# Layer loop of the fused graph layers: placement of the segment-row prefetch on the sync queue, and the form of the activation engine's wait for prefetched rows

A Trainium2 kernel in raw Bass, reviewed for correctness before it was run.

## The reference

~~~python
import numpy as np
import jax
import jax.numpy as jnp
def _softmax(x, axis=-1):
    return jax.nn.softmax(x, axis=axis)
def _gelu(x):
    return jax.nn.gelu(x, approximate=True)
def _silu(x):
    return jax.nn.silu(x)
def _sigmoid(x):
    return jax.nn.sigmoid(x)
def _layernorm(x, axis=-1, eps=1e-05):
    m = jnp.mean(x, axis=axis, keepdims=True)
    v = jnp.var(x, axis=axis, keepdims=True)
    return (x - m) / jnp.sqrt(v + eps)
def _scatter_add(tgt, idx, src, axis=0):
    return tgt.at[idx].add(src)
def _segment_sum(src, seg, n):
    return jax.ops.segment_sum(src, seg, n)
kernel_name = 'mk_gnn_resnorm_d2_gnn_r64_b9f274'
def setup_inputs(seed: int=0):
    np.random.seed(seed)
    _w = jnp.asarray
    def _rec_inputs():
        import jax
        import jax.numpy as jnp
        _gk = jax.random.key(seed)
        x = -0.0003713 + 1 * jax.random.normal(jax.random.fold_in(_gk, 1), (100000, 128), jnp.float32)
        src = jax.random.randint(jax.random.fold_in(_gk, 2), (25000,), 0, 100000, jnp.int32)
        dst = jax.random.randint(jax.random.fold_in(_gk, 3), (25000,), 0, 100000, jnp.int32)
        _o = jnp.argsort(dst, stable=True)
        src = src[_o]
        dst = dst[_o]
        edge_attr_3 = -3.57403e-05 + 0.999761 * jax.random.normal(jax.random.fold_in(_gk, 12), (25000, 3), jnp.float32)
        return (x, src, dst, edge_attr_3)
    x, src, dst, edge_attr_3 = _rec_inputs()
    def _L0_gnn_setup():
        import jax, jax.numpy as jnp
        import numpy as np
        N_NODES = 100000
        N_EDGES = 25000
        IN_FEAT = 128
        INTER = 128
        OUT_FEAT = 128
        key = jax.random.key(seed)
        k_h, k_w, k_s, k_d, k_w1, k_w2 = jax.random.split(key, 6)
        h = jax.random.normal(k_h, (N_NODES, IN_FEAT), dtype=jnp.float32)
        w = jax.random.normal(k_w, (N_EDGES, 3), dtype=jnp.float32)
        src = jax.random.randint(k_s, (N_EDGES,), 0, N_NODES, dtype=jnp.int32)
        dst = jax.random.randint(k_d, (N_EDGES,), 0, N_NODES, dtype=jnp.int32)
        W1 = jax.random.normal(k_w1, (INTER, IN_FEAT + 3), dtype=jnp.float32) * jnp.sqrt(2.0 / (INTER + IN_FEAT + 3))
        b1 = jnp.zeros((INTER,), dtype=jnp.float32)
        W2 = jax.random.normal(k_w2, (OUT_FEAT, IN_FEAT + INTER), dtype=jnp.float32) * jnp.sqrt(2.0 / (OUT_FEAT + IN_FEAT + INTER))
        return {'h': h, 'w': w, 'src': src, 'dst': dst, 'W1': W1, 'b1': b1, 'W2': W2}
    _L0_gnn_all = _L0_gnn_setup()
    _L0_gnn_in = {k: v for k, v in _L0_gnn_all.items() if k in ('W1', 'b1', 'W2')}
    del _L0_gnn_all
    def _L1_gnn_setup():
        import jax, jax.numpy as jnp
        import numpy as np
        N_NODES = 50000
        N_EDGES = 10000
        D = 128
        L = 3
        def _transformer_conv(x, src, dst, Wq, bq, Wk, bk, Wv, bv, Ws, bs):
            n = x.shape[0]
            d = Wq.shape[1]
            q = x @ Wq + bq
            k = x @ Wk + bk
            v = x @ Wv + bv
            skip = x @ Ws + bs
            logits = jnp.sum(q[dst] * k[src], axis=-1) * (1.0 / jnp.sqrt(jnp.asarray(d, x.dtype)))
            m = jax.ops.segment_max(logits, dst, num_segments=n)
            e = jnp.exp(logits - m[dst])
            z = jax.ops.segment_sum(e, dst, num_segments=n)
            alpha = e / jnp.maximum(z[dst], 1e-16)
            agg = jax.ops.segment_sum(alpha[:, None] * v[src], dst, num_segments=n)
            return agg + skip
        key = jax.random.key(seed)
        ks = jax.random.split(key, 10)
        s = 1.0 / np.sqrt(D)
        inp = {'x': jax.random.normal(ks[0], (N_NODES, D), dtype=jnp.float32), 'edge_index': jax.random.randint(ks[1], (2, N_EDGES), 0, N_NODES, dtype=jnp.int32), 'Wq': jax.random.normal(ks[2], (L, D, D), dtype=jnp.float32) * s, 'bq': jax.random.normal(ks[3], (L, D), dtype=jnp.float32) * 0.02, 'Wk': jax.random.normal(ks[4], (L, D, D), dtype=jnp.float32) * s, 'bk': jax.random.normal(ks[5], (L, D), dtype=jnp.float32) * 0.02, 'Wv': jax.random.normal(ks[6], (L, D, D), dtype=jnp.float32) * s, 'bv': jax.random.normal(ks[7], (L, D), dtype=jnp.float32) * 0.02, 'Ws': jax.random.normal(ks[8], (L, D, D), dtype=jnp.float32) * s, 'bs': jax.random.normal(ks[9], (L, D), dtype=jnp.float32) * 0.02}
        return inp
    _L1_gnn_all = _L1_gnn_setup()
    _L1_gnn_in = {k: v for k, v in _L1_gnn_all.items() if k in ('Wq', 'bq', 'Wk', 'bk', 'Wv', 'bv', 'Ws', 'bs')}
    del _L1_gnn_all
    return {'x': x, 'src': src, 'dst': dst, 'edge_attr_3': edge_attr_3, 'L0_gnn_W1': _L0_gnn_in['W1'], 'L0_gnn_b1': _L0_gnn_in['b1'], 'L0_gnn_W2': _L0_gnn_in['W2'], 'L1_gnn_Wq': _L1_gnn_in['Wq'], 'L1_gnn_bq': _L1_gnn_in['bq'], 'L1_gnn_Wk': _L1_gnn_in['Wk'], 'L1_gnn_bk': _L1_gnn_in['bk'], 'L1_gnn_Wv': _L1_gnn_in['Wv'], 'L1_gnn_bv': _L1_gnn_in['bv'], 'L1_gnn_Ws': _L1_gnn_in['Ws'], 'L1_gnn_bs': _L1_gnn_in['bs']}
def reference(x, src, dst, edge_attr_3, L0_gnn_W1, L0_gnn_b1, L0_gnn_W2, L1_gnn_Wq, L1_gnn_bq, L1_gnn_Wk, L1_gnn_bk, L1_gnn_Wv, L1_gnn_bv, L1_gnn_Ws, L1_gnn_bs):
    import jax
    import jax.numpy as jnp
    def _L0_gnn_ref(h, w, src, dst, W1, b1, W2):
        import jax, jax.numpy as jnp
        import numpy as np
        N_NODES = 100000
        N_EDGES = 25000
        IN_FEAT = 128
        INTER = 128
        OUT_FEAT = 128
        m = jnp.concatenate([h[src], w], axis=1)
        tmp = jax.nn.relu(m @ W1.T + b1)
        h_N = jax.ops.segment_sum(tmp, dst, num_segments=N_NODES)
        h_total = jnp.concatenate([h, h_N], axis=1)
        return jax.nn.relu(h_total @ W2.T)
    def _L1_gnn_ref(x, edge_index, Wq, bq, Wk, bk, Wv, bv, Ws, bs):
        import jax, jax.numpy as jnp
        import numpy as np
        N_NODES = 50000
        N_EDGES = 10000
        D = 128
        L = 3
        def _transformer_conv(x, src, dst, Wq, bq, Wk, bk, Wv, bv, Ws, bs):
            n = x.shape[0]
            d = Wq.shape[1]
            q = x @ Wq + bq
            k = x @ Wk + bk
            v = x @ Wv + bv
            skip = x @ Ws + bs
            logits = jnp.sum(q[dst] * k[src], axis=-1) * (1.0 / jnp.sqrt(jnp.asarray(d, x.dtype)))
            m = jax.ops.segment_max(logits, dst, num_segments=n)
            e = jnp.exp(logits - m[dst])
            z = jax.ops.segment_sum(e, dst, num_segments=n)
            alpha = e / jnp.maximum(z[dst], 1e-16)
            agg = jax.ops.segment_sum(alpha[:, None] * v[src], dst, num_segments=n)
            return agg + skip
        src = edge_index[0]
        dst = edge_index[1]
        n_layers = Wq.shape[0]
        h = x
        for l in range(n_layers):
            h = _transformer_conv(h, src, dst, Wq[l], bq[l], Wk[l], bk[l], Wv[l], bv[l], Ws[l], bs[l])
            if l < n_layers - 1:
                h = jax.nn.relu(h)
        return h
    edge_index = jnp.stack([src, dst])
    x = _layernorm(x + _L0_gnn_ref(x, edge_attr_3, src, dst, L0_gnn_W1, L0_gnn_b1, L0_gnn_W2), axis=-1)
    x = _layernorm(x + _L1_gnn_ref(x, edge_index, L1_gnn_Wq, L1_gnn_bq, L1_gnn_Wk, L1_gnn_bk, L1_gnn_Wv, L1_gnn_bv, L1_gnn_Ws, L1_gnn_bs), axis=-1)
    return x
_drawn_inputs = setup_inputs
def setup_inputs(seed=0):
    import zlib
    import numpy as np
    out = dict(_drawn_inputs(seed))
    spreads = {'L0_gnn_b1': (0.0, 0.571)}
    factors = {'edge_attr_3': 2.867, 'L1_gnn_bq': 64.0, 'L1_gnn_bk': 64.0, 'L1_gnn_bv': 6.316}
    for name, (base, spread) in spreads.items():
        noise = np.random.default_rng([zlib.crc32(name.encode()), seed]).standard_normal(out[name].shape)
        drawn = base * np.exp(spread * noise) if base else spread * noise
        out[name] = jnp.asarray(drawn.astype(out[name].dtype))
    for name, factor in factors.items():
        out[name] = (out[name] * factor).astype(out[name].dtype)
    return out
~~~

## The kernel before

This version passed the check below.

Parts that the change does not touch are left out, as marked.

~~~python
import numpy as np
import concourse.bass as bass
from concourse import mybir
from concourse.alu_op_type import AluOpType as ALU
from contextlib import ExitStack
FP32 = mybir.dt.float32
BF16 = mybir.dt.bfloat16
I32 = mybir.dt.int32
U8 = mybir.dt.uint8
ACT = mybir.ActivationFunctionType
N_NODES, N_EDGES, D = 100000, 25000, 128
P = 128
J = 4
T = P * J
NT = -(-N_EDGES // T)
NC = NT * J
NS = NC * P
HC = NC // 2
LAYERS = 3
DENSE_TILES = -(-N_NODES // T)
UNROLL = 4
FIRST = -UNROLL
SPLIT = 96
SKIP_AT = LAYERS * (D + 1)
LAST_AT = SKIP_AT + LAYERS * D
NBIAS = LAST_AT + D
ATTRS = 4
TERMS = 9 * ATTRS
ROWS = 96
BIG = 1.0e30
EPS = 1e-5
SKIP = 1.0e6
def iterations_end(last):
    return UNROLL * -(-(NT + last + 1) // UNROLL)
SRC_LAST, DST_LAST, A_LAST, B_LAST = 7, 7, 4, 7
SRC_NODES = FIRST
DST_NODES = SRC_NODES + iterations_end(SRC_LAST) - FIRST
FIX = 3
GROUPS = (8, 8, 8, 8, 8, 5, 4)
NG = len(GROUPS)
GROUP_FIRST = [sum(GROUPS[:g]) for g in range(NG + 1)]
GC = J * max(GROUPS)
MASKS = 7
LAG = max(GROUPS) + 6
LAYER_END = [NT + LAG + 3] * (LAYERS - 1) + [NT + 6]
NODE_EVERY = [4] * (LAYERS - 1) + [1]
def layer_nodes(l):
    return [i for i in range(FIRST, LAYER_END[l]) if i % NODE_EVERY[l] == 0]
LAYER_NODES = [DST_NODES + iterations_end(DST_LAST) - FIRST + sum(len(layer_nodes(k)) for k in range(l)) for l in range(LAYERS)]
# ... lines 50 to 52 left out
def gnn_program(nc, x, xsrc_idx, xdst_idx, slot_ids, dst_pad, wT, w1a, w1b, w2a, w2b,
                wqT, wkT, bq, wv, bv, ws, bs, bs_col, which_part, out):
    ctx = ExitStack()
    with ctx:
        def sb(name, shape, dt=FP32):
            return ctx.enter_context(nc.sbuf_tensor(name, shape, dt))
        def pb(name, shape=(P, 512), dt=FP32):
            return ctx.enter_context(nc.psum_tensor(name, list(shape), dt))
        def sem(name):
            return ctx.enter_context(nc.semaphore(name))
        U = [nc.dram_tensor(f"u{l}", (2 * NS, D), FP32).ap() for l in range(LAYERS)]
        msg_d = nc.dram_tensor("msg_d", (NS, D), FP32).ap()
        hs_d = nc.dram_tensor("hs_d", (NS, D), FP32).ap()
        map_d = nc.dram_tensor("map_d", (N_NODES, 1), FP32).ap()
        found_d = nc.dram_tensor("found_d", (NT, P, J), FP32).ap()
        srcslot_d = nc.dram_tensor("srcslot_d", (NT, P, J), I32).ap()
        scat_d = nc.dram_tensor("scat_d", (NT, P, J), I32).ap()
        attr_d = nc.dram_tensor("attr_d", (3 * ATTRS, NS), BF16).ap()
        seg_d = nc.dram_tensor("seg_d", (NC, 2 * P), U8).ap()
        lanes_d = nc.dram_tensor("lanes_d", (NC, MASKS * P), FP32).ap()
        link_d = nc.dram_tensor("link_d", (3, 2 * NC), FP32).ap()
        cross_d = nc.dram_tensor("cross_d", (1, 2 * NC), FP32).ap()
        tail_d = nc.dram_tensor("tail_d", (1, NS), BF16).ap()
        fix_d = [nc.dram_tensor(f"fix_d{l}", (FIX, NC * (D + 1)), BF16).ap() for l in range(LAYERS)]
# ... lines 77 to 125 left out
        def phase(name, shape, dt=FP32):
            return shared.enter_context(nc.sbuf_tensor(name, shape, dt))
# ... lines 128 to 182 left out
        NODE_STEPS, OUT_STEPS = 6, 4
        Z_STEP, Y_STEP, X1_STEP = 1, 2, 5
        block = ctx.enter_context(nc.Block())
        def pipeline(eng, step, last, nodes_from=None, every=1, nodes_until=None, back=10, flat=False):
            end, block = iterations_end(last), UNROLL * every
            def node_at(i):
                if nodes_from is None or i % every or (nodes_until is not None and i >= nodes_until):
                    return None
                return nodes_from + (i - FIRST) // every
            def stages(i):
                edge = [0 <= i - s < NT for s in range(-2, back + 1)]
                n = node_at(i - i % every)
                return edge + [n is not None and 0 <= n - s < DENSE_TILES for s in range(-3, 11)]
            def run(i, known, turn=0):
                n = node_at(known)
# ... lines 198 to 207 left out
            while i < end:
                blocks = 0
                while i + block * (blocks + 1) <= end and all(
                        stages(k) == stages(i) for k in range(i + block * blocks, i + block * (blocks + 1))):
                    blocks += 1
# ... lines 213 to 223 left out
        def after(eng, chain, n):
            if not (isinstance(n, int) and n <= 0):
                eng.wait_ge(chain, n)
        def count(base, t, k=1):
# ... lines 228 to 230 left out
        def node_slots(ring, u):
            return 16 * len(range(u, DENSE_TILES, ring))
        def in_slot(ring, u, phases, by=16):
            return by * phases * len(range(u, NT, ring))
        def bias_rows(at, n, copies):
# ... lines 236 to 248 left out
        def node_store(sp, i, u, on):
            if on(9):
                t, k = i - 9, (u - 9) % 2
                sp.wait_ge(act_out, count(0, t))
                if isinstance(t, int) and t == DENSE_TILES - 1:
                    sp.wait_ge(o_out[1 - k], node_slots(2, 1 - k))
                sp.dma_start(rows_of(out, node_row(t)), ob[:, k]).then_inc(o_out[k], 16)
        def node_pe(pe, i, u, on, y_bank=1):
# ... lines 257 to 266 left out
            def h3():
                if on(6):
                    t, k = i - 6, (u - 6) % 2
                    pe.wait_ge(act_h2T, count(0, t))
                    pe.wait_ge(act_x1T, count(0, min(i - 4, DENSE_TILES - 1) if isinstance(i, int) else i - 4))
                    if on(7) and not on(4):
                        pe.wait_ge(dve_node, step_at(i - 1, Z_STEP if y_bank == 1 else 2))
                    nc.tensor.matmul(bank[2][:, :].rearrange("p (j f) -> p j f", j=J), parts[:, :],
# ... lines 275 to 279 left out
            def y():
                if on(1):
                    t, k = i - 1, (u - 1) % 2
                    pe.wait_ge(act_xT, count(0, t))
                    if on(6) and y_bank == 1:
                        pe.wait_ge(act_h2T, count(0, i - 6))
                    elif on(2):
# ... lines 287 to 293 left out
            if on(4):
                t, k = i - 4, u % 2
                pe.wait_ge(act_x1T, count(0, t))
                pe.wait_ge(act_xT, count(0, min(i, DENSE_TILES - 1) if isinstance(i, int) else i))
                if on(5) and not on(0):
                    pe.wait_ge(act_h1T, count(0, t - 1))
                nc.tensor.matmul(bank[0][:, :], ws_s[:, 0, :], x1T[:, k, :], start=True, stop=True).then_inc(pe_h1, 1)
# ... lines 301 to 310 left out
            if on(5):
                t, k = i - 5, (u - 5) % 2
                pe.wait_ge(act_h1T, count(0, t))
                pe.wait_ge(dve_node, step_at(min(i, DENSE_TILES) if isinstance(i, int) else i, Y_STEP))
                if on(6) and (y_bank != 1 or not on(1)):
                    pe.wait_ge(act_h2T, count(0, t - 1))
                nc.tensor.matmul(bank[1][:, :], ws_s[:, 1, :], h1T[:, k, :], start=True, stop=True).then_inc(pe_h2, 1)
# ... lines 318 to 464 left out
        seg_in = [sem(f"seg_in{k}") for k in range(4)]
        hr_in = [sem(f"hr_in{k}") for k in range(3)]
        fix_in = [sem(f"fix_in{k}") for k in range(2)]
        s_cols, s_fixd, s_fixout, s_fixbias, s_segout = (sem(n) for n in ("s_cols", "s_fixd", "s_fixout", "s_fixbias", "s_segout"))
# ... lines 469 to 506 left out
        prep_end = [(attr_io, 32), (terms_clear, 2), (parts_ready, 2), (s_w, 176), (consts_ready, 2), (s_scout, 16), (s_mapset, 16),
                    (masks_ready, 1)]
        src_end = ([(q[k], in_slot(2, k, 1)) for q in S_out for k in range(2)]
                   + [(m_out[k], in_slot(4, k, 1, 64)) for k in range(4)] + [(s_lanes, 176)])
        dst_end = [(q[k], in_slot(2, k, 1)) for q in (e1_out, f_out) for k in range(2)] + [(act_hT, NT)]
        def layer_end(l):
            done = [(ah_out[k], in_slot(4, k, l + 1)) for k in range(4)] + [(a_v, NT * (l + 1)), (soft_dve, 6 * NG * (l + 1))]
            if l == LAYERS - 1:
                return done + node_end
            return (done + [(e1_out[k], in_slot(2, k, l + 2)) for k in range(2)]
                    + [(b_v[1], 4 * NT * (l + 1)), (relu_ready, NT * (l + 1))])
        def layer_steps(l, step):
# ... lines 519 to 536 left out
        def carry(dve, t, k, segs, j, ps, chain, at, weight=None, linked=None):
            after(dve, chain, at + j)
            before = g1T[:, k, j * P - 1:j * P] if j else g1T[:, 1 - k, T - 1:T]
            if isinstance(t, int) and t == 0 and j == 0:
                before = zcol[:, :]
            if weight is not None:
# ... lines 543 to 548 left out
        def group_weight(t, j):
            return carry_w[:, GROUP_FIRST.index(t):GROUP_FIRST.index(t) + 1] if t and j == 0 and t in GROUP_FIRST else None
        def chunk_major(shift):
            return bass.AP(dst_pad.tensor, shift, [[P, HC], [HC * P, 2], [1, P]])
# ... lines 553 to 561 left out
        def _(sp):
# ... lines 563 to 632 left out
            def dst_step(i, u, on, node):
# ... lines 634 to 649 left out
                    if not isinstance(t, int) or t >= 4:
                        sp.wait_ge(t_v[1], count(0, t - 4, 4))
                        settle(sp)
                    sp.dma_start(seg[:, k], seg_rows(t)).then_inc(seg_in[k], 16)
                if on(2):
                    t, k, k4 = i - 2, u % 2, (u - 2) % 4
                    sp.wait_ge(tg_in[k4], slot_count(0, t, k4, 4, 128))
                    settle(sp)
                    sp.dma_start(found_d[bass.ds(t, 1)].rearrange("o p j -> p (o j)"), found[:, k, :]).then_inc(
                        f_out[k], 16)
                if on(7):
                    t, k = i - 7, (u - 7) % 2
                    sp.wait_ge(edge_ready, count(0, t))
                    settle(sp)
                    sp.dma_start(edge_rows(U[0], t), e1[:, k]).then_inc(e1_out[k], 16)
                if isinstance(i, int) and i == NT + 3:
                    wait_all(sp, [(f_out[k], in_slot(2, k, 1)) for k in range(2)])
                    sp.dma_start(logit_c[:, :].rearrange("p (t j) -> p t j", j=J),
                                 found_d.rearrange("t p j -> p t j")).then_inc(s_fd, 16)
                if isinstance(i, int) and i == NT + 5:
                    sp.wait_ge(s_fc, 3)
                    sp.dma_start(srcslot_d.rearrange("t p j -> p t j"),
                                 idx_all[:, :].rearrange("p (t j) -> p t j", j=J)).then_inc(s_fo, 16)
                node_store(sp, *node)
            pipeline(sp, dst_step, DST_LAST, DST_NODES)
            wait_all(sp, dst_end)
            sp.wait_ge(s_fo, 16)
            def slots_in(t, k):
                sp.dma_start(gi[:, k, :], srcslot_d[bass.ds(t, 1)].rearrange("o p j -> p (o j)")).then_inc(gi_in[k], 16)
            for l in range(LAYERS):
                slots_in(0, 0)
                slots_in(1, 1)
                sp.wait_ge(terms_clear, 4)
                sp.dma_start(fixes[0:FIX].rearrange("p k (j f) -> p (k j) f", j=J),
                             biases[0:SPLIT:32, l * (D + 1):(l + 1) * (D + 1)].unsqueeze(1).broadcast_to([FIX, 2 * J, D + 1])
                             ).then_inc(s_fixbias, 16)
                sp.wait_ge(s_fixd, 2 * (l + 1))
                for n in range(FIX):
                    sp.dma_start(bass.AP(fix_d[l].tensor, n * NC * (D + 1), [[D + 1, HC], [HC * (D + 1), 2], [1, D + 1]]),
                                 fixparts[:, n]).then_inc(s_fixout, 16)
                sp.wait_ge(s_fixout, 16 * FIX * (l + 1))
                def layer_step(i, on, node, l=l):
                    b0, fused = l * NT, l < LAYERS - 1
                    node_load(sp, *node)
                    if on(-2):
                        t, k = i + 2, (i + 2) % 4
                        if t >= 4:
                            sp.wait_ge(ag_in[k], slot_count(in_slot(4, k, l, 64), t - 4, k, 4, 64))
                        if t >= 2:
                            slots_in(t, k)
                    if on(0):
                        t, k = i, i % 2
                        if t >= 2:
                            sp.wait_ge(a_e, count(b0, t - 2))
                        sp.dma_start(ends[FIX:2 * FIX, k, :], tail_d[:, t * T:(t + 1) * T].broadcast_to([FIX, T])).then_inc(
                            fix_in[k], 16)
                        sp.dma_start(fixes[FIX:2 * FIX, k, :], fix_d[l][:, t * J * (D + 1):(t + 1) * J * (D + 1)]).then_inc(
                            fix_in[k], 16)
                    if on(2):
                        t, k = i - 2, (i - 2) % 4
                        sp.wait_ge(ag_in[k], slot_count(in_slot(4, k, l, 64), t, k, 4, 64))
                        sp.dma_start(edge_rows(hs_d, t), er[:, k, :, 0:D]).then_inc(ah_out[k], 16)
                    g = group_of(i, 2)
                    if g is not None:
                        c, n = chunks_of(g)
                        if l or g:
                            sp.wait_ge(soft_dve, soft_count(l, g, 0, 6))
                        sp.dma_start(lanes[0:n].rearrange("c m e -> c (m e)"), lanes_d[c:c + n, :]).then_inc(lanes_in, 16)
                        sp.dma_start(links[:, :, 1:2 * n + 1], link_d[:, 2 * c:2 * (c + n)].unsqueeze(0)).then_inc(lanes_in, 16)
                    if fused and on(LAG - 3):
                        t = i - LAG + 3
                        sp.wait_ge(ah_out[t % 4], slot_count(in_slot(4, t % 4, l), t, t % 4, 4))
                        if t >= 3:
                            sp.wait_ge(b_e[0], count(b0, t - 3))
                        sp.dma_start(hr[:, t % 3], edge_rows(hs_d, t)).then_inc(hr_in[t % 3], 16)
                    if fused and on(LAG - 2):
                        t = i - LAG + 2
                        if t >= 4:
                            sp.wait_ge(b_v[1], count(4 * b0, t - 4, 4))
                        sp.dma_start(bseg[:, t % 4], seg_rows(t)).then_inc(seg_in[t % 4], 16)
                    if fused and on(LAG + 2):
                        t = i - LAG - 2
                        sp.wait_ge(b_rows, count(b0, t))
                        sp.dma_start(edge_rows(U[l + 1], t), e1[:, t % 2]).then_inc(e1_out[t % 2], 16)
                    node_store(sp, *node)
                layer_steps(l, layer_step)
                wait_all(sp, layer_end(l))
            def out_step(i, u, on, node):
                l = LAYERS - 1
                b0 = l * NT
                if on(-1):
                    t, k = i + 1, (i + 1) % 4
                    if t >= 4:
                        sp.wait_ge(b_e[0], count(b0, t - 4))
                    sp.dma_start(er[:, k, :, 0:D], edge_rows(hs_d, t)).then_inc(rows_in[k], 16)
                    if t >= 4:
                        sp.wait_ge(b_v[1], count(4 * b0, t - 4, 4))
                    sp.dma_start(bseg[:, k], seg_rows(t)).then_inc(seg_in[k], 16)
                if on(0):
                    t, k = i, i % 4
                    if t >= 4:
                        sp.wait_ge(b_z, count(0, t - 4))
                    sp.dma_start(skipr[:, k], edge_rows(U[0], t)).then_inc(skip_in[k], 16)
            pipeline(sp, out_step, B_LAST, flat=True)
            wait_all(sp, [(s_fin[k], in_slot(2, k, 1, 64)) for k in range(2)])
        @block.gpsimd
        def _(gp):
            gp.memset(ident[:, :], 0.0).then_inc(s_id, 1)
            gp.wait_ge(s_id, 1)
            gp.affine_select(out=ident[:, :], in_=ident[:, :], compare_op=ALU.not_equal, fill=1.0, base=0,
                             pattern=[[-1, P]], channel_multiplier=1).then_inc(s_id, 1)
            gp.memset(one[:, :], 1.0).then_inc(s_id, 1)
            gp.memset(zcol[:, :], 0.0).then_inc(s_id, 1)
            gp.memset(er[:, :, :, :], 1.0).then_inc(s_id, 1)
            gp.wait_ge(s_id, 5)
            wait_all(gp, prep_end)
            def src_step(i, u, on, node):
                if on(-1):
                    t, k = i + 1, (u + 1) % 4
                    gp.wait_ge(i_in[k], slot_count(0, t, k, 4, 48))
                    if not isinstance(t, int) or t >= 4:
                        gp.wait_ge(s_e[0], count(0, t - 4))
                        gp.wait_ge(s_v[0], (t - 4) * 5 + 1)
                        settle(gp)
                    for j in range(J):
                        gp.indirect_dma_start(er[:, k, j, 0:D], None, x, bass.IndirectOffsetOnAxis(gi[:, k, j:j + 1], 0)
                                              ).then_inc(g_in[k], 16)
                    for j in range(J):
                        gp.indirect_dma_start(map_d, bass.IndirectOffsetOnAxis(gm[:, k, j:j + 1], 0), slotv[:, k, j:j + 1],
                                              None, bounds_check=N_NODES - 1, oob_is_err=False).then_inc(m_out[k], 16)
            pipeline(gp, src_step, SRC_LAST, SRC_NODES)
            wait_all(gp, src_end)
            def dst_step(i, u, on, node):
                if on(1):
                    t, k = i - 1, (u - 1) % 4
                    k2 = (u - 1) % 2
                    gp.wait_ge(gi_in[k], slot_count(0, t, k, 4, 32))
                    if not isinstance(t, int) or t >= 4:
                        gp.wait_ge(t_e[0], count(0, t - 4))
                        gp.wait_ge(t_v[2], (t - 4) * 5 + 1)
                    if not isinstance(t, int) or t >= 2:
                        gp.wait_ge(f_out[k2], slot_count(0, t - 2, k2, 2))
                        settle(gp)
                    for j in range(J):
                        gp.indirect_dma_start(er[:, k, j, 0:D], None, x, bass.IndirectOffsetOnAxis(gi[:, k, j:j + 1], 0)
                                              ).then_inc(tg_in[k], 16)
                        gp.indirect_dma_start(found[:, k2, j:j + 1], None, map_d,
                                              bass.IndirectOffsetOnAxis(gm[:, k, j:j + 1], 0)).then_inc(tg_in[k], 16)
            pipeline(gp, dst_step, DST_LAST, DST_NODES)
            wait_all(gp, dst_end)
            gp.wait_ge(s_fo, 16)
            for l in range(LAYERS):
                def a_step(i, u, on, node, l=l):
                    if on(0):
                        t, k = i, u % 4
                        gp.wait_ge(gi_in[k], slot_count(in_slot(4, k, 1, 32) + in_slot(4, k, l), t, k, 4))
                        if not isinstance(t, int) or t >= 4:
                            gp.wait_ge(a_v, count(l * NT, t - 4))
                            gp.wait_ge(ah_out[k], slot_count(in_slot(4, k, l), t - 4, k, 4))
                            settle(gp)
                        for j in range(J):
# ... lines 811 to 824 left out
            pipeline(gp, out_step, B_LAST)
            wait_all(gp, [(s_fin[k], in_slot(2, k, 1, 64)) for k in range(2)])
        @block.tensor
        def _(pe):
# ... lines 829 to 843 left out
            def src_step(i, u, on, node):
# ... lines 845 to 892 left out
                if on(5):
                    t, k = i - 5, (u - 5) % 2
                    pe.wait_ge(s_a[3], count(0, t))
                    pe.wait_ge(s_a[0], count(0, min(i, NT - 1) if isinstance(i, int) else i))
                    if on(6) and not on(0):
                        pe.wait_ge(s_a[4], count(0, t - 1))
                    for j in range(J):
                        mm = nc.tensor.transpose(bank[3][:, j * P:(j + 1) * P], g1T[:, k, j * P:(j + 1) * P], ident[:, :])
                    mm.then_inc(s_e[5], 1)
                    pe.wait_ge(s_a[1], count(0, min(i - 1, NT - 1) if isinstance(i, int) else i - 1))
                    if on(6) and not on(1):
                        pe.wait_ge(s_a[5], count(0, t - 1))
                    nc.tensor.matmul(bank[4][:, :], ws_s[:, 1, :], g1T[:, k, :], start=True, stop=True).then_inc(s_e[6], 1)
                if on(6):
                    t, k = i - 6, u % 2
                    pe.wait_ge(s_a[5], count(0, t))
                    pe.wait_ge(s_v[0], (min(i - 1, NT - 1) if isinstance(i, int) else i - 1) * 5 + 1)
                    if on(7) and not on(1):
                        pe.wait_ge(s_a[6], count(0, t - 1))
                    for j in range(J):
# ... lines 913 to 957 left out
            for l in range(LAYERS):
# ... lines 959 to 965 left out
                def layer_step(i, on, node, l=l, b0=b0):
                    fused = l < LAYERS - 1
                    g = group_of(i, 3)
                    if g is not None:
# ... lines 970 to 991 left out
                    if on(2):
                        t, k = i - 2, i % 2
                        pe.wait_ge(fix_in[k], slot_count(in_slot(2, k, l, 32), t, k, 2, 32))
                        if t:
                            pe.wait_ge(a_v, count(b0, t - 1))
# ... lines 997 to 1003 left out
                        mm.then_inc(a_e, 1)
                    if fused and on(LAG + 1):
                        t = i - LAG - 1
                        if t:
                            pe.wait_ge(b_rows, count(b0, t - 1))
                        nc.tensor.matmul(bank[6][:, :], ws_s[:, l, :], hT[:, t * T:(t + 1) * T], start=True, stop=False)
                        pe.wait_ge(b_v[1], count(b0 * 4, t, 4))
                        nc.tensor.matmul(bank[6][:, :], wv_s[:, l, :], g1T[:, t % 2, :], start=False, stop=True).then_inc(b_e[1], 1)
                    if fused and on(LAG):
                        t = i - LAG
                        pe.wait_ge(b_scaled, count(b0, t))
                        pe.wait_ge(b_v[0], count(b0, t))
# ... lines 1016 to 1021 left out
                    node_pe(pe, *node)
                    if fused and on(LAG + 1):
                        t = i - LAG - 1
                        pe.wait_ge(relu_ready, count(b0, t))
                        for j in range(J):
# ... lines 1027 to 1064 left out
        def _(act):
# ... lines 1066 to 1114 left out
                    if on(6):
                        act.wait_ge(s_e[6], count(0, t - 2))
                    nc.scalar.activation(g1T[:, k, :], bank[7][:, :], ACT.Relu, bias=bscol_s[:, 0:1]).then_inc(s_a[3], 1)
                if on(5):
                    t, k = i - 5, (u - 5) % 2
                    act.wait_ge(s_e[5], count(0, t))
                    if on(7):
                        act.wait_ge(S_out[2][k], slot_count(0, t - 2, k, 2))
                    nc.scalar.activation(r1[:, k], chunk_rows(bank[3][:, :]), ACT.Copy).then_inc(s_a[4], 1)
                    act.wait_ge(s_e[6], count(0, t))
                    if on(7):
                        act.wait_ge(s_e[7], count(0, t - 2))
                    nc.scalar.activation(g2T[:, k, :], bank[4][:, :], ACT.Relu, bias=bscol_s[:, 1:2]).then_inc(s_a[5], 1)
                if on(6):
                    t, k = i - 6, u % 2
                    act.wait_ge(s_e[7], count(0, t))
                    if on(8):
                        act.wait_ge(S_out[3][k], slot_count(0, t - 2, k, 2))
                    nc.scalar.activation(r2[:, k], chunk_rows(bank[5][:, :]), ACT.Copy).then_inc(s_a[6], 1)
            pipeline(act, src_step, SRC_LAST, SRC_NODES)
            wait_all(act, src_end)
            def dst_step(i, u, on, node):
                if on(2):
                    t, k = i - 2, u % 2
                    act.wait_ge(t_e[0], count(0, t))
                    if on(4):
                        act.wait_ge(t_e[2], count(0, t - 2))
                    nc.scalar.activation(eT[:, k, :], bank[3][:, :], ACT.Copy).then_inc(act_eT, 1)
                node_x(act, *node)
                if on(5):
                    act.wait_ge(t_v[2], (i - 4) * 5)
                    root(emv[:, (u - 5) % 2, :, 1], ers[:, :], edge_root)
                node_act(act, *node)
                if on(6):
                    t, k = i - 6, u % 2
                    act.wait_ge(t_v[2], (i - 5) * 5 + 4)
                    if on(8):
                        act.wait_ge(e1_out[k], slot_count(0, t - 2, k, 2))
                        act.wait_ge(t_e[3], count(0, t - 2))
                    edge_out(k, ey[:, (u - 6) % 4])
                if on(7):
                    t = i - 7
                    act.wait_ge(t_e[3], count(0, t))
                    nc.scalar.activation(hT[:, bass.ds(t * T, T)], bank[7][:, :], ACT.Copy).then_inc(act_hT, 1)
            pipeline(act, dst_step, DST_LAST, DST_NODES)
            wait_all(act, dst_end)
            for l in range(LAYERS):
                b0 = l * NT
                def layer_step(i, on, node, l=l, b0=b0):
                    fused = l < LAYERS - 1
                    if fused and on(LAG + 2):
                        t, k = i - LAG - 2, (i - LAG) % 2
                        act.wait_ge(b_e[2], count(b0, t))
                        if t >= 2:
                            act.wait_ge(e1_out[k], slot_count(in_slot(2, k, l + 1), t - 2, k, 2))
                        nc.scalar.activation(e1[:, k], chunk_rows(bank[6][:, :]), ACT.Copy).then_inc(b_rows, 1)
                    node_x(act, *node)
                    node_act(act, *node)
                    g = group_of(i, 3)
                    if g is not None:
                        c, n = chunks_of(g)
                        act.wait_ge(soft_dve, soft_count(l, g, 1, 6))
                        nc.scalar.activation(lane_e[0:n, :], lane_e[0:n, :], ACT.Exp).then_inc(soft_act, 1)
                    g = group_of(i, 4)
                    if g is not None:
                        c, n = chunks_of(g)
                        act.wait_ge(soft_dve, soft_count(l, g, 3, 6))
                        nc.scalar.activation(row_x[:, 0:2 * n + 1], row_x[:, 0:2 * n + 1], ACT.Exp).then_inc(soft_act, 1)
                    if fused and on(LAG + 1):
                        t = i - LAG - 1
                        act.wait_ge(b_e[1], count(b0, t))
                        nc.scalar.activation(hT[:, t * T:(t + 1) * T], bank[6][:, :], ACT.Relu,
                                             bias=bsv_s[:, l:l + 1]).then_inc(relu_ready, 1)
                    if fused and on(LAG - 1):
                        t = i - LAG + 1
                        act.wait_ge(hr_in[t % 3], slot_count(in_slot(3, t % 3, l), t, t % 3, 3))
                        act.wait_ge(soft_dve, soft_count(l, tile_group(t), 6, 6))
                        scale_rows(hr[:, t % 3], t)
                layer_steps(l, layer_step)
                wait_all(act, layer_end(l))
            def out_step(i, u, on, node):
                b0 = (LAYERS - 1) * NT
                if on(0):
                    t, k4 = i, i % 4
                    act.wait_ge(rows_in[k4], slot_count(in_slot(4, k4, 1), t, k4, 4))
                    scale_rows(er[:, k4], t)
                if on(4):
                    t, k = i - 4, u % 4
                    if not isinstance(t, int) or t >= 4:
                        act.wait_ge(s_fin[k % 2], slot_count(0, t - 4, k % 2, 2, 64))
                        settle(act)
                    act.dma_start(gi[:, k, :], scat_d[bass.ds(t, 1)].rearrange("o p j -> p (o j)")).then_inc(bi_in[k], 16)
                if on(5):
                    act.wait_ge(b_v[2], (i - 4) * OUT_STEPS)
                    root(emv[:, (u - 5) % 2, :, 1], ers[:, :], edge_root)
                if on(6):
                    t, k = i - 6, u % 2
                    act.wait_ge(b_v[2], (i - 5) * OUT_STEPS + 3)
                    if on(8):
                        act.wait_ge(s_fin[k], slot_count(0, t - 2, k, 2, 64))
                    edge_out(k, zr[:, (u - 6) % 4])
            pipeline(act, out_step, B_LAST, flat=True)
        @block.vector
        def _(dve):
            steps = [0]
            def link(op):
                steps[0] += 1
                op.then_inc(s_vl, 1)
                dve.wait_ge(s_vl, steps[0])
            nc.vector.memset(eps_s[:, :], EPS)
            nc.vector.memset(minus[:, :], -1.0).then_inc(consts_ready, 1)
            nc.vector.memset(w1b_s[:, :], 0.0).then_inc(terms_clear, 1)
            nc.vector.memset(wt[:, :, :], 0.0).then_inc(terms_clear, 1)
            dve.wait_ge(terms_clear, 2)
            link(nc.vector.memset(parts[:, :], 0.0))
            for k in range(0, SPLIT, 32):
                nc.vector.memset(parts[k:k + 1, :], 1.0)
            dve.wait_ge(s_w, 176)
            dve.wait_ge(consts_ready, 1)
            for l in range(LAYERS):
                op = nc.vector.tensor_scalar(bq_wide[:, l * SPLIT:(l + 1) * SPLIT], minus[:, 0:SPLIT], 0.0, bq_s[:, l:l + 1],
                                             ALU.mult, ALU.add)
            op.then_inc(consts_ready, 1)
            dve.wait_ge(s_seg, 64)
            link(nc.vector.tensor_tensor(va[:, :, :], di[:, :, :], dp[:, :, :], ALU.not_equal))
            link(nc.vector.tensor_tensor(last[:, :, :], di[:, :, :], dn[:, :, :], ALU.not_equal))
            link(nc.vector.tensor_scalar(notstart, va[:, :, :], -1.0, 1.0, ALU.mult, ALU.add))
            link(nc.vector.tensor_scalar(notlast, last[:, :, :], -1.0, 1.0, ALU.mult, ALU.add))
            link(nc.vector.tensor_scalar(nb, va[:, :, :], -BIG, None, ALU.mult))
            for k in range(2):
                link(nc.vector.tensor_tensor_scan(vb[:, k, :], va[:, k, :], va[:, k, :], 0.0, ALU.add, ALU.max))
            link(nc.vector.tensor_copy(ordb[:, :, :], vb[:, :, :]))
            link(nc.vector.tensor_scalar(firstb[:, :, :], vb[:, :, :], 0.0, None, ALU.is_equal))
            for k in range(2):
                link(nc.vector.tensor_tensor_scan(vc[:, k, ::-1], notlast[:, k, ::-1], notlast[:, k, ::-1], 1.0, ALU.mult, ALU.mult))
            link(nc.vector.tensor_copy(tailb[:, :, :], vc[:, :, :]))
            link(nc.vector.scalar_tensor_tensor(vd[:, :, :], notlast, SKIP, di[:, :, :], ALU.mult, ALU.add))
            nc.vector.tensor_tensor(bsv_s[:, :], bscol_s[:, :], bvcol_s[:, :], ALU.add).then_inc(ord_ready, 1)
            dve.wait_ge(s_wt, 1)
            for l in range(LAYERS):
                nc.vector.tensor_copy(a_s[:, l, :], bank[l][:, 0:D + 1])
                op = nc.vector.tensor_copy(bias_raw[:, l * (D + 1):(l + 1) * (D + 1)], bank[3 + l][0:SPLIT, 0:D + 1])
            op.then_inc(s_wt, 1)
            dve.wait_ge(s_b, 32)
            link(nc.vector.tensor_copy(bias_raw[:, LAST_AT:], bias_raw[:, LAST_AT - D:LAST_AT]))
            link(nc.vector.tensor_tensor(bias_raw[:, SKIP_AT:LAST_AT], bias_raw[:, SKIP_AT:LAST_AT],
                                         bias_rest[:, 0:LAYERS * D], ALU.add))
            link(nc.vector.tensor_copy(biases[:, :], bias_raw))
            link(nc.vector.tensor_tensor(bias_rest, bias_raw, biases[:, :], ALU.subtract))
            nc.vector.tensor_copy(biases[32:64, :], bias_rest[32:64, :])
            link(nc.vector.tensor_copy(biases[64:96, :], bias_rest[64:96, :]))
# ... lines 1266 to 1334 left out
            def dst_step(i, u, on, node):
# ... lines 1336 to 1368 left out
                edge_means(dve, 4, 1, i, u, on, chain, at)
                if isinstance(i, int) and i == NT + 4:
                    dve.wait_ge(s_fd, 16)
                    nc.vector.tensor_scalar(alpha_c[:, :], slot_all[:, :], float(NS + 1), None, ALU.add).then_inc(s_fc, 1)
# ... lines 1373 to 1384 left out
            for l in range(LAYERS):
# ... lines 1386 to 1398 left out
                def layer_step(i, on, node, l=l, b0=b0):
                    fused = l < LAYERS - 1
                    g = group_of(i, 6)
                    if g is not None:
# ... lines 1403 to 1405 left out
                        dve.wait_ge(soft_dve, soft_count(l, g, 6, 6))
                    if fused and on(LAG - 1):
                        t = i - LAG + 1
                        dve.wait_ge(seg_in[t % 4], slot_count(in_slot(4, t % 4, l + 1), t, t % 4, 4))
                        if t >= 2:
                            dve.wait_ge(b_e[0], count(b0, t - 2))
# ... lines 1412 to 1447 left out
                    if on(2):
                        t, k4 = i - 2, (i - 2) % 4
                        dve.wait_ge(ag_in[k4], slot_count(in_slot(4, k4, l, 64), t, k4, 4, 64))
                        dve.wait_ge(a_e, count(b0, t))
                        if t:
# ... lines 1453 to 1458 left out
                        op.then_inc(a_v, 1)
                    if fused and on(LAG):
                        t = i - LAG
                        dve.wait_ge(b_e[0], count(b0, t))
                        if t >= 2:
# ... lines 1464 to 1495 left out
            def out_step(i, u, on, node):
# ... lines 1497 to 1503 left out
                if on(0):
                    dve.wait_ge(seg_in[i % 4], slot_count(in_slot(4, i % 4, l + 1), i, i % 4, 4))
                    if on(2):
                        dve.wait_ge(b_e[0], count(b0, i - 2))
# ... lines 1508 to 1529 left out
def kernel(**inputs):
# ... lines 1531 to 1540 left out
    arrays = {
# ... lines 1542 to 1550 left out
        "w1b": _np.tile(_np.concatenate([get["L0_gnn_W1"][:, D:].T, get["L0_gnn_b1"][None, :]]), (9, 1)),
# ... lines 1552 to 1565 left out
    for name, a in arrays.items():
        a = _np.ascontiguousarray(a)
        given[f"in_{name}"] = a
        args[name] = nc.dram_tensor(f"in_{name}", a.shape, _mybir.dt.from_np(a.dtype), kind="ExternalInput").ap()
    args["out"] = nc.dram_tensor("out_rows", (N_NODES, D), _mybir.dt.float32, kind="ExternalOutput").ap()
# ... lines 1571 to 1573 left out
~~~

## The change

In the two fused layers the sync engine prefetches, for each edge tile, its `hs_d` rows into `hr` and its segment rows into `bseg`. The version issues both loads from the same stage, `LAG - 3`, so that the segment rows start one step earlier and have longer to land before the vector engine needs them at `LAG - 1`. The guard on reuse of the four `bseg` slots stays with the load. The scalar engine's wait on `hr_in` is written out as a closed formula for the three-slot ring.

~~~diff
--- before.py
+++ after.py
@@ -721,10 +721,8 @@
                         sp.wait_ge(ah_out[t % 4], slot_count(in_slot(4, t % 4, l), t, t % 4, 4))
                         if t >= 3:
                             sp.wait_ge(b_e[0], count(b0, t - 3))
                         sp.dma_start(hr[:, t % 3], edge_rows(hs_d, t)).then_inc(hr_in[t % 3], 16)
-                    if fused and on(LAG - 2):
-                        t = i - LAG + 2
                         if t >= 4:
                             sp.wait_ge(b_v[1], count(4 * b0, t - 4, 4))
                         sp.dma_start(bseg[:, t % 4], seg_rows(t)).then_inc(seg_in[t % 4], 16)
                     if fused and on(LAG + 2):
@@ -1186,9 +1184,9 @@
                         nc.scalar.activation(hT[:, t * T:(t + 1) * T], bank[6][:, :], ACT.Relu,
                                              bias=bsv_s[:, l:l + 1]).then_inc(relu_ready, 1)
                     if fused and on(LAG - 1):
                         t = i - LAG + 1
-                        act.wait_ge(hr_in[t % 3], slot_count(in_slot(3, t % 3, l), t, t % 3, 3))
+                        act.wait_ge(hr_in[t % 3], in_slot(3, t % 3, l) + 16 * (t // 3 + 1))
                         act.wait_ge(soft_dve, soft_count(l, tile_group(t), 6, 6))
                         scale_rows(hr[:, t % 3], t)
                 layer_steps(l, layer_step)
                 wait_all(act, layer_end(l))
~~~

## The check

The check is the build for the chip, then a run in the instruction-level simulator with its race detector on. The run must end, and the outputs must be finite and agree with the reference within bounds. The ways it can end:

A. it passes
B. a data race: two accesses to the same memory (SBUF, PSUM or DRAM) that nothing orders, a PSUM bank conflict among them
C. a semaphore race: a wait that different increments can meet, or an increment or clear that is not ordered with a wait and can change what the wait sees
D. deadlock or hang: instructions wait on each other for ever, whether the build finds the cycle, the simulator stops, or the run times out
E. NaN or inf turns up in an output or on the way
F. wrong values: finite, but they differ from the reference by more than the check allows
G. a read of memory that was never written or still holds another tile's data, or an access out of bounds
H. the build refuses the kernel: no space, an operand or instruction that the hardware rules do not allow, or a check of the builder such as low-precision accumulation
I. the chip stops the program with an error

## The review, before the run

Constants: `NT` = 49, `LAG` = 14, and a fused layer runs to step 65. The merged stage is `on(11)`, so tile t is loaded at step t+11, for steps 11 to 59. Every tile still gets one `hr` load and one `bseg` load per fused layer. The inherited `t = i - LAG + 3` is the right tile for `bseg[:, t % 4]`, `seg_rows(t)` and the semaphore index.

**Reuse of `bseg`, the riskiest point.** The slot of tile t last held tile t-4. The visible use is in the vector engine: it waits on `seg_in` at `LAG - 1`, and at `LAG` it waits on `b_e[0]` and then runs the carry steps. The carry steps raise `b_v[1]` four times per tile.
- The load still waits with `sp.wait_ge(b_v[1], count(4 * b0, t - 4, 4))`, which is all four increments of tile t-4.
- Moving the load does lose an incidental order. Before, the sync queue had already passed the `hr` wait for tile t+1, `b_e[0]` of t-2. Now it has passed only `b_e[0]` of t-3.
- That would matter only if something read `bseg` after the fourth carry. The vector engine's stage body is partly hidden. `out_step`, however, reuses the same four slots behind `b_v[1]` of t-4 plus only `b_e[0]` of t-4, and the dst phase guards `seg` with `t_v[1]` of t-4. The explicit guard therefore appears to be the complete one.

**Deadlock.** At step i = t+11 the sync engine now waits for the carry of tile t-4, which is vector work of step t+10.
- Just above it already waits for `b_e[0]` of t-3, which is tensor work of step t+11.
- At that step the tensor queue first runs `on(LAG + 1)` for tile t-4, including `pe.wait_ge(b_v[1], count(b0 * 4, t, 4))`. Only then does it reach `on(LAG)` for t-3.
- The new wait is thus already implied by the one before it and adds no blocking. Example: t = 10 at step 21 waits for `b_e[0]` of tile 7. The tensor engine gets there only after `b_v[1]` of tile 6, which is the value now asked for.
- The stores that follow in the step, `e1` and `node_store`, come after an `hr` wait that was there before.

**`seg_in` counts.** The dst phase gives one pass per slot and each fused layer one more, matching the base `in_slot(4, t % 4, l + 1)`. Slot 0 gets 13 loads per pass (208), the others 12 (192). Tile t+4 cannot be issued until `b_v[1]` of t, which follows the vector engine's `seg_in` wait for t. Two loads never share an open wait.

**Layer boundaries.** Tiles 0 to 3 have no reuse wait. For layer 1, `layer_end(0)` includes `(b_v[1], 4 * NT * (l + 1))`. For layer 0, `dst_end` precedes the layer, and the first load still comes at step 11. `out_step` starts with the same counts as before, because the number of loads is unchanged.

**`hr_in` formula.** Each load gives 16 on slot t % 3. Tile t is load t//3 + 1 of its slot, so `in_slot(3, t % 3, l) + 16 * (t // 3 + 1)` is exact. Tile 5 needs 32 on slot 2, and tile 48 needs 272 on slot 0. Layer 1 starts from 272, 256 and 256. `t` is a Python integer here, since it already indexes a list of semaphores. The `slot_count` body is hidden, but its other uses fit the same arithmetic.

**`hr` reuse.** The `b_e[0]` wait for t-3 is unchanged, and so is the `ah_out` wait that orders the `hs_d` read after its store.

**Other.** No PSUM bank, dtype, shape, access pattern or arithmetic changes. The vector engine still waits on `seg_in` before reading, so an earlier load cannot give an uninitialised read.

Least trust: the hidden carry body, should it read `bseg` after its last `b_v[1]` increment.

A 93%, B 3%, C 1%, D 1.5%, E 0.2%, F 0.6%, G 0.3%, H 0.3%, I 0.1%.

Forecast: A.

## The result

The version passed the check. It also gave the right result on a Trainium2 chip.

## An earlier try

An earlier version of this change failed with a semaphore race:

~~~text
SemaphoreRace: Activation (I-19446) waits for semaphore $137 hr_in1 >= 31, which can be met part-way through SP (I-1746) (incremented it to 32): on hardware the wait may pass before all of it has landed.
~~~

From that version to this one:

~~~diff
--- before.py
+++ after.py
@@ -1179,19 +1179,19 @@
                         act.wait_ge(soft_dve, soft_count(l, g, 3, 6))
                         nc.scalar.activation(row_x[:, 0:2 * n + 1], row_x[:, 0:2 * n + 1], ACT.Exp).then_inc(soft_act, 1)
                     if fused and on(LAG + 1):
                         t = i - LAG - 1
                         act.wait_ge(b_e[1], count(b0, t))
                         nc.scalar.activation(hT[:, t * T:(t + 1) * T], bank[6][:, :], ACT.Relu,
                                              bias=bsv_s[:, l:l + 1]).then_inc(relu_ready, 1)
                     if fused and on(LAG - 1):
                         t = i - LAG + 1
-                        act.wait_ge(hr_in[t % 3], slot_count(in_slot(3, t % 3, l), t, t % 3, 3))
+                        act.wait_ge(hr_in[t % 3], in_slot(3, t % 3, l) + 16 * (t // 3 + 1))
                         act.wait_ge(soft_dve, soft_count(l, tile_group(t), 6, 6))
                         scale_rows(hr[:, t % 3], t)
                 layer_steps(l, layer_step)
                 wait_all(act, layer_end(l))
             def out_step(i, u, on, node):
                 b0 = (LAYERS - 1) * NT
                 if on(0):
                     t, k4 = i, i % 4
                     act.wait_ge(rows_in[k4], slot_count(in_slot(4, k4, 1), t, k4, 4))
~~~

## Which parts matter

Each of these was run through the same check:

- the change without its part at lines 725 to 726 (from `if fused and on(LAG - 2):`) of the kernel before: passed the check
- the change without its part at lines 1190 to 1190 (from `act.wait_ge(hr_in[t % 3], slot_count(in_slot(3, t % 3, l), t, t % 3, 3`) of the kernel before: failed with a semaphore race ("SemaphoreRace: Activation (I-19446) waits for semaphore $137 hr_in1 >= 31, which can be met part-way through SP (I-1746) (incremented it to 32): on hardware the wait may pass before all of it has landed.")

## Why

**The `hr_in` wait decides the result.** `act.wait_ge(hr_in[t % 3], in_slot(3, t % 3, l) + 16 * (t // 3 + 1))` asks for exactly what the loads give. Each load of slot `t % 3` adds 16, and tile t is load t//3 + 1 of its slot in that layer. Tile 1 needs 16 and tile 4 needs 32. Tile 48 needs 272 on slot 0, its last value in layer 0. The base keeps layer 1 apart: without it, tile 4 of layer 1 would wait for 32, which layer 0 has long passed.

**The old wait was not the same number.** With the merged loads and the `slot_count` form, the tool reported a wait for `hr_in1 >= 31` while a load raised it to 32. On slot 1 in layer 0, 32 belongs to tile 4, its second load. The body of `slot_count` is left out, but 31 fits a rule that adds `by // ring` per tile: 16 + 3 * (16 // 3) = 16 + 15. The rings of two and four lose nothing under that rule with the increments printed here. The ring of three loses one per trip.

**Why 31 is a fault.** The Trainium skill's page "DMA: Bandwidth & Descriptors" says the semaphore climbs as each DMA engine's share lands, and that an intermediate count does not say which bytes are there. At 31 one share of tile 4 may still be missing when `scale_rows(hr[:, t % 3], t)` starts. If the inferred rule holds, the shortfall grows to 16 at tile 48, where 256 is the count left by tile 45. No run reported that wait.

**The runs side by side.**
- Old placement with the old wait passed (the kernel before).
- Old placement with the new wait passed.
- Merged placement with the old wait failed.
- Merged placement with the new wait passed.

The wait is therefore the necessary part here. The merge is sound with it, and it exposed the weak wait.

**Reuse of `bseg`.** The slot's last tile is t-4, and the load still follows `sp.wait_ge(b_v[1], count(4 * b0, t - 4, 4))`. The passing run supports this guard, together with the `b_e[0]` wait just above it, as sufficient after the move. By the tensor engine's order in the next paragraph, the `b_e[0]` wait for tile t-3 already implies it; dropping the guard was not run.

**No cycle on the sync queue.** At step t+11 the sync engine first waits for `b_e[0]` of tile t-3, then for `b_v[1]` of tile t-4. In the tensor engine's code the `on(LAG + 1)` stage comes first at that step. It waits for `b_v[1]` of t-4 before the `on(LAG)` stage handles t-3. The new wait is met by the time the older one passes.

**Counts on `seg_in`.** Each tile still gives one load per fused layer, so the bases in the vector engine's waits are unchanged.

**Not settled.** The runs do not show why the kernel before passed with the same short wait. An order through other waits or left-out lines could explain it. The exact rule in `slot_count` is inferred from one reported number.

## On a chip

The version gave the right result on a Trainium2 chip, so that question is closed for the run made. The version with the wait for 31 has no chip run shown. By the skill's DMA page the last share could land late there without an error, so even a correct output would not prove such a wait safe.

## The review in hindsight

The forecast was right, and the deciding step is there: "Each load gives 16 on slot t % 3", worked through to 32 for tile 5 and 272 for tile 48. The deadlock argument for the moved `bseg` load also agrees with the passing run.

One real flaw lies in the remark on the old form: "The `slot_count` body is hidden, but its other uses fit the same arithmetic." The other uses printed have rings of two or four, which divide their increments, so they fit an exact rule and a rounding one alike. Only the ring of three could tell them apart. The intent likewise treated the rewrite as a change of form, when the runs show it as the part without which the merge fails. The hidden body could not be read, but the review could have marked the equivalence as untested and noted that 3 does not divide 16.

## What to carry to other kernels

When a helper turns a tile number into a semaphore count, work it out for every ring size in use, above all one that does not divide the increment of 16. A DMA wait that alone orders its engine after the load must ask for the full multiple of 16; there, one less already admits a load that has not fully landed. A passing check does not prove an old wait exact: here the same wait passed with one placement of a load and was reported with another. After moving a prefetch, recheck the waits of its neighbours too.
